# A change to a kernel

A Trainium2 kernel in Tile. Each change is traced through the code before it is run; then its result is given, and at the end why.

## The inputs

The reference program's inputs, by name, type and shape:

~~~text
x: float32 [4, 512, 256]
ctx_2048: float32 [4, 1024, 512]
mask_S_fk1: float32 [512]
mask_S_fk0: float32 [512]
L0_xattn_Wq: float32 [256, 1024]
L0_xattn_Wk: float32 [512, 1024]
L0_xattn_Wv: float32 [512, 1024]
L0_xattn_Wo: float32 [1024, 256]
L0_xattn_bo: float32 [256]
L0_xattn_token_indices_A: int32 [2]
L0_xattn_token_indices_B: int32 [2]
L1_xattn_wq: float32 [256, 256]
L1_xattn_wk: float32 [512, 64]
L1_xattn_wv: float32 [512, 64]
L1_xattn_wo: float32 [256, 256]
L1_xattn_norm_w: float32 [256]
L2_xattn_Wq: float32 [256, 1024]
L2_xattn_Wk: float32 [512, 1024]
L2_xattn_Wv: float32 [512, 1024]
L2_xattn_Wo: float32 [1024, 256]
L2_xattn_bo: float32 [256]
L2_xattn_token_indices_A: int32 [2]
L2_xattn_token_indices_B: int32 [2]
L3_xattn_Wq: float32 [256, 1024]
L3_xattn_Wk: float32 [512, 1024]
L3_xattn_Wv: float32 [512, 1024]
L3_xattn_Wo: float32 [1024, 256]
L3_xattn_bo: float32 [256]
L3_xattn_token_indices_A: int32 [2]
L3_xattn_token_indices_B: int32 [2]
~~~

## The kernel

This version passes the check below. Parts that the changes do not touch are left out, as marked.

~~~python
from contextlib import ExitStack
import concourse.bass as bass
import concourse.tile as tile
from concourse import mybir
from concourse.masks import make_identity
from concourse._compat import with_exitstack
FP = mybir.dt.float32
BF = mybir.dt.bfloat16
I32 = mybir.dt.int32
AF = mybir.ActivationFunctionType
ALU = mybir.AluOpType
AX = mybir.AxisListType
PSUM = bass.MemoryType.PSUM
P = 128
B, S, C = 4, 512, 256
T, CT = 1024, 512
NI = S // P
NT = T // P
KC = C // P
KT = CT // P
EPS = 1e-5
SUPPRESS = 20.0
class Group:
    def __init__(self, **kw):
        self.__dict__.update(kw)
        self.masked = self.l != 1
        self.rows = [slice(64 * j, 64 * (j + 1)) for j in range(2)]
        self.name = f"{self.l}_{self.b}_{self.u}"
def units(b):
    out = []
    for l in range(4):
        for u in range(8):
            out.append(
                Group(l=l, b=b, u=u, p=u, r=u // 2, h=u % 2, first=u == 0, last=u == 7)
            )
    return out
MASKED_TURNS = (
# ... lines 38 to 40 left out
GROUPED_TURNS = (
# ... lines 42 to 44 left out
def order():
    streams = [units(0) + units(2), units(1) + units(3)]
    steps = []
    for turns in zip(MASKED_TURNS, GROUPED_TURNS):
        steps.append([None if s == "." else streams[int(s)].pop(0) for s in turns])
        assert all(g is None or g.masked == (n == 0) for n, g in enumerate(steps[-1]))
    assert not any(streams)
    return steps
@with_exitstack
def kernel_body(ctx: ExitStack, tc: tile.TileContext, a: dict, out: bass.AP):
    nc = tc.nc
    def pool(name, **kw):
        return ctx.enter_context(tc.tile_pool(name=name, bufs=1, **kw))
    sb = pool("sb")
    ps = pool("ps", space=PSUM)
    def t_(shape, tag, name, bufs=1, dtype=FP):
        return sb.tile(shape, dtype, tag=tag, name=name, bufs=bufs)
    ps_all = ps.tile([P, 8, S], FP, tag="ps", name="ps")
    given_back = dict.fromkeys(range(8), 0)
    returns = [0]
    class Place:
        def __init__(self, width=2, beside=None):
            free = given_back
            if width == 2:
                at = min(
                    (n for n in range(0, 8, 2) if n in free and n + 1 in free),
                    key=lambda n: max(free[n], free[n + 1]),
                )
            else:
                at = min(free, key=lambda n: free[n] + (2 if n ^ 1 in free else 0))
                if beside and beside.banks[0] ^ 1 in free:
                    at = beside.banks[0] ^ 1
            self.banks = range(at, at + width)
            for n in self.banks:
                del free[n]
            self.ap = ps_all[:, at : at + width, :].rearrange("p n q -> p (n q)")
        def back(self):
            returns[0] += 1
            for n in self.banks:
                given_back[n] = returns[0]
    st_all = t_([P, 15, 2 * S], "st", "st")
    ACC, TOP = 12, 14
    def st_slot(n):
        return st_all[:, n, :]
    def ring(n):
        return st_slot(n % 12)
    ctx.enter_context(tc.manual_schedule())
    ident = t_([P, P], "ident", "ident")
    make_identity(nc, ident)
# ... lines 94 to 104 left out
    )
    nc.vector.tensor_scalar(row16[:, 1:2], row16[:, 0:1], -1.0, None, ALU.mult)
    def one_row(j):
        t = ident[:, j : j + 1]
        return t
# ... lines 110 to 119 left out
    aug_q = t_([P, S], "aug_q", "aug_q", dtype=BF)
    aug_k = {}
    MASKED = (0, 2, 3)
    NX = 4 * len(MASKED)
    FAR = 4.0 * T
    rank = t_([P, NX], "rank", "rank")
    key_rows = {}
    def order_keys():
# ... lines 128 to 140 left out
        nc.tensor.matmul(tok_all, lhsT=ones, rhs=tok_f, start=True, stop=True)
        def room(n, k=NX):
            return st_slot(ACC)[:, n * 256 : n * 256 + k]
        def square(n):
            return room(n, NX * NX).rearrange("p (j i) -> p j i", i=NX)
        def of_j(t):
            return t.rearrange("p (j o) -> p j o", o=1).to_broadcast([P, NX, NX])
        def of_i(t):
            return t.rearrange("p (o i) -> p o i", o=1).to_broadcast([P, NX, NX])
        tok, valid, first, far = (t_([P, NX], n, n) for n in ("tok", "valid", "first", "far"))
        pos, key = t_([P, NT], "pos", "pos"), t_([P, NT], "key", "key")
        col, some = t_([P, 1], "col", "col"), t_([P, 4], "some", "some")
        before = square(0)
# ... lines 154 to 185 left out
        nc.vector.reduce_sum(key, beyond, axis=AX.X)
# ... lines 187 to 201 left out
        def st_tile(name, shape, _n=[9]):
            _n[0] += 1
            return st_slot(_n[0] // 2)[:, _n[0] % 2 * S :][:, 0 : shape[1]]
# ... lines 205 to 225 left out
    def make_keys():
        key = st_slot(ACC + 1)[:, 0:P]
# ... lines 228 to 230 left out
        for i, l in enumerate(MASKED):
# ... lines 232 to 239 left out
            nc.vector.tensor_scalar(at[0], at[0], part[:, 3:4], None, ALU.mult)
            aug_k[l] = t_([P, P], f"aug_k{l}", f"aug_k{l}", dtype=BF)
            nc.vector.scalar_tensor_tensor(
                aug_k[l], at[1], part[:, 4:5], at[0], ALU.mult, ALU.add
            )
    columns = {}
    def load_column(name):
        t = t_([P, KC], "col" + name, "col" + name)
        nc.sync.dma_start(out=t, in_=a[name].rearrange("(k p) -> p k", p=P))
        columns[name] = t
# ... lines 250 to 252 left out
    def new_state(l, b):
        x_at[l, b] = x_free.pop(0)
        xs[l, b] = x_all[:, x_at[l, b]]
        return xs[l, b]
    def drop_state(l, b):
        x_free.append(x_at[l, b])
    A11, A12, S3, A22, S1, S2, S4 = range(7)
    def of_context(b, i):
        return ctx_t[b][:, 2 * i : 2 * i + 2, :]
    def on_pool(out_, one, other, op):
        nc.gpsimd.tensor_tensor(out_, one, other, op)
    def combine_context(b):
        x = lambda i: of_context(b, i)
        on_pool(x(S1), x(S3), x(A22), ALU.add)
        on_pool(x(S2), x(S1), x(A11), ALU.subtract)
        on_pool(x(S4), x(A12), x(S2), ALU.subtract)
    def combine_context_last(b):
        on_pool(of_context(b, S3), of_context(b, S3), of_context(b, A11), ALU.subtract)
    def load_parts(b, first):
        at_slot = [-1]
        def raw_tile(name, shape):
            if not first:
                return t_(list(shape), "stage", name)
            at_slot[0] += 1
            return st_slot(at_slot[0]).rearrange("p (i c) -> p i c", i=shape[1])
        def part_x():
            raw = raw_tile(f"xraw{b}", (P, NI, C))
            nc.sync.dma_start(out=raw, in_=a["x"][b].rearrange("(i p) c -> p i c", p=P))
            def rest():
                x = new_state(0, b)
                w = Place()
                m = w.ap
                for kc in range(KC):
                    for i in range(NI):
                        nc.tensor.transpose(
                            m[:, kc * S + i * P : kc * S + (i + 1) * P],
                            raw[:, i, kc * P : (kc + 1) * P], ident,
                        )
                return lambda: (nc.scalar.copy(x, m.rearrange("p (k q) -> p k q", q=S)), w.back())
            return rest
        def part_ctx(n):
# ... lines 294 to 296 left out
            for i in range(2):
                nc.gpsimd.indirect_dma_start(
                    out=raw[:, i, :], out_offset=None,
                    in_=a["ctx_2048"].rearrange("b t c -> (b t) c"),
                    in_offset=bass.IndirectOffsetOnAxis(
                        ap=key_rows[b][:, 2 * n + i : 2 * n + i + 1], axis=0
                    ),
                )
            def rest():
                w = Place()
                m = w.ap
                for k in range(KT):
                    for i in range(2):
                        nc.tensor.transpose(
                            m[:, (2 * k + i) * P : (2 * k + i + 1) * P],
                            raw[:, i, k * P : (k + 1) * P], ident,
                        )
                def evacuate():
                    half, at = n // 2, 2 * P * (n % 2)
                    nc.scalar.copy(
                        ctx_t[b][:, 4 * half : 4 * half + 4, at : at + 2 * P],
                        m.rearrange("p (k q) -> p k q", q=2 * P),
                    )
                    w.back()
                    if n == 3:
                        combine_context(b)
                        if not first:
                            combine_context_last(b)
                return evacuate
            return rest
        context = [lambda n=n: part_ctx(n) for n in range(4)]
        return [part_x] + context if first else context + [part_x]
    def w_tile(g, n, kk, bufs):
        return t_([P, kk, P], f"w{n}", f"w{n}_{g.name}", bufs=bufs)
    def load_grouped_kv(g, n):
        w = w_tile(g, "1", KT, 1)
        nc.gpsimd.memset(w, 0.0)
        for k in range(KT):
            nc.sync.dma_start(
                out=w[:, k, :].rearrange("p (g d) -> p g d", d=32)[:, :, 0:16],
                in_=a[f"L1_xattn_w{n}"][k * P : (k + 1) * P, :].rearrange("p (g d) -> p g d", d=16),
            )
        return w
    def load_pair(kind, q, w=None):
        g = masked[2 * q]
        if w is None:
            w = t_([P, KT, 2 * P], "w2", f"w{kind}_{g.name}")
        nc.sync.dma_start(
            out=w,
            in_=a[f"L{g.l}_xattn_W{kind}"][:, g.p * P : (g.p + 2) * P].rearrange("(k p) c -> p k c", p=P),
        )
        weights[kind, q] = w
    weights = {}
    def combine_weights(kind, q):
        w = weights[kind, q]
        t = t_([P, 3, 2, P], "t2", f"t{kind}_{masked[2 * q].name}")
        b11, b12, b21, b22 = (
            w[:, 2 * i : 2 * i + 2, j * P : (j + 1) * P] for i in range(2) for j in range(2)
        )
        t3, t2, t4 = (t[:, i] for i in range(3))
        on_pool(t3, b12, b22, ALU.subtract)
        on_pool(b12, b12, b11, ALU.subtract)
        on_pool(t2, b22, b12, ALU.subtract)
        on_pool(t4, b21, t2, ALU.subtract)
        weights[kind, q] = [b11, b12, b21, b22, t2, t3, t4]
# ... lines 362 to 378 left out
    def load_o(g):
        if g.masked or g.h == 1:
            g.wo = t_([P, C], "wo", f"wo_{g.name}", bufs=3)
        if g.masked:
            nc.sync.dma_start(out=g.wo, in_=a[f"L{g.l}_xattn_Wo"][g.p * P : (g.p + 1) * P, :])
        elif g.h == 1:
            nc.gpsimd.memset(g.wo, 0.0)
            for i in range(4):
                at = 64 * i + 16 * g.r
                nc.sync.dma_start(out=g.wo[32 * i : 32 * i + 16, :], in_=a["L1_xattn_wo"][at : at + 16, :])
    gq = {}
    def k_plain(g, n, w, b, j):
        if n == 0:
            g.kt = t_([P, T], "kt", f"kt_{g.name}", bufs=2)
        place = Place(1)
        m = place.ap
        for k in range(KT):
            nc.tensor.matmul(
                m, lhsT=w[:, k, j * P : (j + 1) * P], rhs=ctx_t[b][:, 4 * n + k, :],
                start=(k == 0), stop=(k == KT - 1),
            )
        return lambda: (nc.scalar.copy(g.kt[:, n * 512 : (n + 1) * 512], m), place.back())
    def pair_products(kind, q):
        pair_of = masked[2 * q : 2 * q + 2]
        b = pair_of[0].b
        b11, t1, b21, b22, t2, t3, t4 = weights[kind, q]
        u2, u3 = (t_([P, S], n, f"{n}_{kind}_{pair_of[0].name}") for n in ("u2", "u3"))
        def to(j, half):
            g = pair_of[j]
            return (g.kt if kind == "k" else g.vt)[:, half * S : (half + 1) * S]
        def product(i, w, out_, then):
            place = Place(1)
            m = place.ap
            x = of_context(b, i)
            if kind == "k":
                for k in range(2):
                    nc.tensor.matmul(m, lhsT=w[:, k, :], rhs=x[:, k, :], start=k == 0, stop=k == 1)
            else:
                for t in range(4):
                    cols = slice(t * P, (t + 1) * P)
                    for k in range(2):
                        nc.tensor.matmul(
                            m[:, cols], lhsT=x[:, k, cols], rhs=w[:, k, :], start=k == 0, stop=k == 1
                        )
            def done():
                nc.scalar.copy(out_, m)
                place.back()
                then()
            return done
        def add(one, other):
            on_pool(one, one, other, ALU.add)
        def p1():
            for j, g in enumerate(pair_of):
                if kind == "k":
                    g.kt = t_([P, T], "kt", f"kt_{g.name}", bufs=2)
                else:
                    g.v = t_([P, NT, P], "v", f"v_{g.name}", bufs=2)
                    g.vt = g.v.rearrange("p t q -> p (t q)")
            return product(A11, b11, u2, lambda: None)
        def p2():
            return product(A12, b21, to(0, 0), lambda: add(to(0, 0), u2))
        def p6():
            return product(S2, t2, to(1, 0), lambda: add(u2, to(1, 0)))
        def p7():
            return product(S3, t3, u3, lambda: add(u3, u2))
        def p4():
            return product(A22, t4, to(0, 1), lambda: add(to(0, 1), u3))
        def p5():
            return product(
                S1, t1, to(1, 1), lambda: (add(u2, to(1, 1)), add(to(1, 1), u3))
            )
        def p3():
            return product(S4, b22, to(1, 0), lambda: add(to(1, 0), u2))
        return [(1.75, p) for p in (p1, p2, p6, p7, p4, p5, p3)]
    def grouped_terms(half, part):
        blocks = ((A11,), (A12,)) if half == 0 else ((A11, S3), (A22,))
        return [(2 * x + k, 2 * part + k) for x in blocks[part] for k in range(2)]
# ... lines 456 to 463 left out
        for half in range(2):
# ... lines 465 to 478 left out
    def v_begin(g, n):
        if n == 0:
            g.v = t_([P, NT, P], "v1", f"v_{g.name}")
        g.v_place = Place(1)
        v_quarter(g, n, 0)
    def v_quarter(g, n, half):
        m = g.v_place.ap
        terms = grouped_terms(n, 0) + grouped_terms(n, 1)
        for t in range(2 * half, 2 * half + 2):
            for i, (x, k) in enumerate(terms):
                nc.tensor.matmul(
                    m[:, t * P : (t + 1) * P],
                    lhsT=ctx_t[g.b][:, x, t * P : (t + 1) * P], rhs=g.wv[:, k, :],
                    start=(i == 0), stop=(i == len(terms) - 1),
                )
# ... lines 494 to 497 left out
        def evacuate():
            nc.scalar.copy(g.v[:, 4 * n : 4 * n + 4, :], m.rearrange("p (t q) -> p t q", q=P))
            w.back()
            if not g.masked:
                v = g.v.rearrange("p t (g d) -> p t g d", d=32)
                nc.scalar.copy(
                    v[:, 4 * n : 4 * n + 4, :, 16:17],
                    ones[:, 0:16].rearrange("p (t g o) -> p t g o", t=4, o=1),
                )
        return evacuate
    def project_q(g):
# ... lines 509 to 516 left out
        for k in range(KC):
            nc.tensor.matmul(m, lhsT=g.wq[:, k, :], rhs=x[:, k, :], start=(k == 0), stop=(k == KC - 1))
        if g.masked and g.last:
            drop_state(g.l, g.b)
        def evacuate():
            if g.masked:
                nc.scalar.mul(g.qt, m, 0.125)
            else:
                for h in range(2):
                    here, there = (slice(64 * i, 64 * (i + 1)) for i in (h, 1 - h))
                    nc.scalar.mul(g.qts[h][here, :], m[here, :], 0.25)
                    nc.scalar.dma_start(out=g.qts[h][there, :], in_=g.qts[h][here, :])
            w.back()
        return evacuate
    def reciprocal_rows(out_, in_, room):
        turned = room[:, 0:S]
        short = t_([P, S // 32, 1], "short", f"short{len(turns)}")
        turns.append(0)
        nc.vector.transpose(turned, in_)
        nc.vector.reciprocal(short, turned.rearrange("p (c r) -> p c r", r=32)[:, :, 0:1])
        nc.vector.transpose(
            out_.rearrange("p (c r) -> p c r", r=32), short.to_broadcast([P, S // 32, 32])
        )
    turns = []
    def norm_square(b):
        gq[b, "xn"] = t_([P, KC, S], "xn", f"xn{b}")
        nc.scalar.activation(gq[b, "xn"], xs[1, b], AF.Square)
    def rms_norm(b, room):
        x, xn, nw = xs[1, b], gq[b, "xn"], columns["L1_xattn_norm_w"]
        w = Place(1)
        m = w.ap
        for k in range(KC):
            nc.tensor.matmul(m, lhsT=ones, rhs=xn[:, k, :], start=(k == 0), stop=(k == KC - 1))
        def evacuate():
            inv = t_([P, S], "stage", f"inv{b}")
            nc.scalar.activation(inv, m, AF.Sqrt, bias=eps, scale=1.0 / C)
            w.back()
            reciprocal_rows(inv, inv, room)
            for k in range(KC):
                nc.vector.scalar_tensor_tensor(
                    xn[:, k, :], x[:, k, :], nw[:, k : k + 1], inv, ALU.mult, ALU.mult
                )
        return evacuate
    def maxima_pair(g, i):
        for odd, w in enumerate(logits_pair(g, i)):
            if i == 0 and odd == 0:
                nc.scalar.copy(g.mx, w.ap)
            else:
                nc.vector.tensor_tensor(g.mx, g.mx, w.ap, ALU.max)
            w.back()
    def logits_pair(g, i):
        ws = [Place(), Place()]
        for odd in range(2):
            for j in range(2):
                rows = slice(64 * odd + 32 * j, 64 * odd + 32 * (j + 1))
                nc.tensor.matmul(
                    ws[odd].ap[:, j * S : (j + 1) * S], lhsT=g.kt[rows, i * P : (i + 1) * P],
                    rhs=g.qt[rows, :], start=True, stop=True,
                )
        return ws
    def lower_queries(g):
        w = Place(1)
        m = w.ap
        for n in range(NI):
            for c in range(4):
                column = NI * (c % 2) + n
                nc.tensor.matmul(
                    m[32 * c : 32 * (c + 1), n * P : (n + 1) * P],
                    lhsT=g.mcol[:, column : column + 1].to_broadcast([P, 32]), rhs=ident,
                    start=True, stop=True,
                )
        nc.vector.scalar_tensor_tensor(g.qt, m, row16[:, 1:2], g.qt, ALU.mult, ALU.add)
        w.back()
    def exponentials_pair(g, i):
        for odd, w in enumerate(logits_pair(g, i)):
            nc.scalar.activation(g.st[2 * i + odd], w.ap, AF.Exp)
            w.back()
    def scores(g, within):
        g.st = [ring(NT * g.n + t) for t in range(NT)]
        g.mx = st_slot(ACC + g.n % 2)
        g.mx_place = Place()
        for t in range(NT):
            w = Place() if t else g.mx_place
            m = w.ap
            keys = slice(t * P, (t + 1) * P)
            for j in range(2):
                nc.tensor.matmul(
                    m[:, j * S : (j + 1) * S], lhsT=g.kt[g.rows[j], keys], rhs=g.qt[g.rows[j], :],
                    start=True, stop=t > 0,
                )
            if t == 0:
                for j in range(2):
                    nc.tensor.matmul(
                        m[:, j * S : (j + 1) * S], lhsT=aug_k[g.l][g.rows[j], keys],
                        rhs=aug_q[g.rows[j], :], start=False, stop=True,
                    )
            nc.scalar.copy(g.st[t], m)
            if t:
                w.back()
                top = g.mx_place.ap
                nc.vector.tensor_tensor(top, top, g.st[t], ALU.max)
            if t == 5:
                within()
    def place_out(g, width=1, beside=None):
        g.place = Place(width, beside)
        g.po, g.psum = g.place.ap[:, 0:S], g.place.ap[:, S:]
    def attend(g, blocks=range(NT)):
        for t in blocks:
            for j in range(2):
                rows = g.rows[j]
                if not g.masked:
                    rows = slice(64 * g.h + 32 * j, 64 * g.h + 32 * (j + 1))
                at, first, last = rows, 0, NT - 1
                if not g.masked:
                    at = slice(64 * (t % 2) + 32 * j, 64 * (t % 2) + 32 * (j + 1))
                    first, last = t % 2, NT - 2 + t % 2
                nc.tensor.matmul(
                    g.po[at, :], lhsT=g.v[:, t, rows], rhs=g.st[t][:, j * S : (j + 1) * S],
                    start=(t == first), stop=(t == last),
                )
    def keep_even(g):
        if g.h == 0:
            gq[g.b, "o"] = t_([P, S], "o1", f"o1_{g.name}")
        nc.scalar.copy(gq[g.b, "o"][64 * g.h : 64 * (g.h + 1), :], g.po[0:64, :])
    def keep_odd(g):
        half = gq[g.b, "o"][64 * g.h : 64 * (g.h + 1), :]
        nc.vector.tensor_tensor(half, half, g.po[64:128, :], ALU.add)
        g.place.back()
    def sums_grouped(g):
        g.place = Place(1)
        g.psum = g.place.ap
        nc.tensor.matmul(
            g.psum, lhsT=sel.rearrange("p g d -> p (g d)"), rhs=gq[g.b, "o"], start=True, stop=True
        )
    def over_quarter(out_, of, op):
        nc.vector.tensor_reduce(
            out_, of.rearrange("p (b x) -> p b x", x=32), AX.X, op, apply_transpose=True
        )
    def over_keys(of, op):
        w = Place(1)
        quarter, half = w.ap[:, 0:32], w.ap[0:64, 32:64]
        other = t_([64, 32], "other", f"other{len(turns)}")
        turns.append(0)
        over_quarter(quarter, of, op)
        nc.vector.tensor_copy(other, quarter[64:128, :])
        nc.vector.tensor_tensor(half, quarter[0:64, :], other, op)
        nc.vector.tensor_copy(other[0:32, :], half[32:64, :])
        return half[0:32, :], other[0:32, :], w
    def max_columns(g):
        one, other, w = over_keys(g.mx, ALU.max)
        g.mcol = t_([P, 2 * NI], "mcol", f"mcol_{g.name}", bufs=3)
        one, other = (t.rearrange("x (c h) -> x h c", h=4) for t in (one, other))
        for h in range(4):
            nc.vector.tensor_tensor(
                g.mcol[32 * h : 32 * (h + 1), :], one[:, h, :], other[:, h, :], ALU.max
            )
        w.back()
    def max_everywhere(g):
        one, other, w = over_keys(g.mx_place.ap, ALU.max)
        every = t_([P, 2 * S // 32, 1], "every", f"every_{g.name}")
        for h in range(4):
            nc.vector.tensor_tensor(every[32 * h : 32 * (h + 1), :, 0], one, other, ALU.max)
        w.back()
        g.mb = g.mx_place.ap
        nc.vector.transpose(
            g.mb.rearrange("p (b r) -> p b r", r=32), every.to_broadcast([P, 2 * S // 32, 32])
        )
    def subtract(g, t):
        nc.vector.tensor_tensor(g.st[t], g.st[t], g.mb, ALU.subtract)
        if t == NT - 1:
            g.mx_place.back()
    def exponentials(g, t):
        st = g.st[t]
        nc.scalar.activation(st, st, AF.Exp)
        if t == 0:
            return
        g.acc = g.mx
        if t < g.now:
            if t < 2:
                running_sum(g, t)
            else:
                summed.append(lambda: running_sum(g, t))
    def attend_last(g):
        place_out(g, 2)
        parts_of = [g.st[t] for t in range(g.now, NT)] + [g.acc]
        def add(n):
            for j in range(2):
                nc.tensor.matmul(
                    g.psum[g.rows[j], :], lhsT=ones[:, 0:64], rhs=parts_of[n][:, j * S : (j + 1) * S],
                    start=(n == 0), stop=(n == NT - g.now),
                )
        for t in range(NT):
            for j in range(2):
                nc.tensor.matmul(
                    g.po[g.rows[j], :], lhsT=g.v[:, t, g.rows[j]], rhs=g.st[t][:, j * S : (j + 1) * S],
                    start=(t == 0), stop=(t == NT - 1),
                )
            if t >= g.now:
                add(t - g.now)
        add(NT - g.now)
        g.ot = t_([P, S], "ot", f"ot_{g.name}", bufs=3)
    def running_sum(g, t):
        nc.gpsimd.tensor_tensor(g.acc, g.st[0] if t == 1 else g.acc, g.st[t], ALU.add)
    def normalise_grouped(g, room):
        g.ot = t_([P, S], "ot", f"ot_{g.name}", bufs=3)
        reciprocal_rows(g.ot, g.psum, room)
        nc.vector.tensor_tensor(g.ot, gq[g.b, "o"], g.ot, ALU.mult)
        g.place.back()
    def reciprocal_sums(g):
        one, other, w = over_keys(g.acc, ALU.add)
        short = t_([P, S // 32, 1], "short", f"short_{g.name}")
        for h in range(4):
            cols = slice(h // 2 * S // 32, (h // 2 + 1) * S // 32)
            nc.vector.tensor_tensor(
                short[32 * h : 32 * (h + 1), :, 0], one[:, cols], other[:, cols], ALU.add
            )
        w.back()
        nc.vector.reciprocal(short, short)
        g.ot = t_([P, S], "ot", f"ot_{g.name}", bufs=3)
        nc.vector.transpose(
            g.ot.rearrange("p (c r) -> p c r", r=32), short.to_broadcast([P, S // 32, 32])
        )
    def normalise(g):
        reciprocal_sums(g)
        scale_out(g)
    def scale_out(g):
        nc.vector.tensor_tensor(g.ot, g.po, g.ot, ALU.mult)
        g.place.back()
    def project_out(g):
        x, acc = xs[g.l, g.b], xs.get((g.l + 1, g.b))
        opens = acc is None
        if opens:
            acc = new_state(g.l + 1, g.b)
        w = Place()
        m = w.ap
        for k in range(KC):
            nc.tensor.matmul(
                m[:, k * S : (k + 1) * S], lhsT=g.wo[:, k * P : (k + 1) * P], rhs=g.ot,
                start=True, stop=True,
            )
        y = m.rearrange("p (k q) -> p k q", q=S)
        def add_last(q):
            nc.vector.tensor_tensor(acc[:, :, q], y[:, :, q], acc[:, :, q], ALU.add)
        def add():
            if g is masked[-1]:
                for i in range(0, NI, 2):
                    add_last(slice(i * P, (i + 2) * P))
                    store(g.b, range(i, i + 2))
                left[g.b] = -1
            elif opens and g.masked:
                bo = columns[f"L{g.l}_xattn_bo"]
                for k in range(KC):
                    nc.vector.scalar_tensor_tensor(
                        acc[:, k, :], y[:, k, :], bo[:, k : k + 1], x[:, k, :], ALU.add, ALU.add
                    )
            else:
                nc.vector.tensor_tensor(acc, y, x if opens else acc, ALU.add)
            if opens and not g.masked:
                drop_state(g.l, g.b)
            w.back()
        left[g.b] -= 1
        return add
    def store(b, blocks=range(NI)):
        x = xs[4, b]
        o = t_([P, NI, C], "stage", f"out{b}_{blocks[0]}")
        w = Place()
        m = w.ap
        for n, i in enumerate(blocks):
            for k in range(KC):
                nc.tensor.transpose(
                    m[:, n * C + k * P : n * C + (k + 1) * P], x[:, k, i * P : (i + 1) * P], ident
                )
        count = len(blocks)
        (nc.vector.tensor_copy if blocks[0] else nc.scalar.copy)(
            o[:, 0:count, :], m[:, 0 : count * C].rearrange("p (i c) -> p i c", c=C)
        )
        if blocks[-1] == NI - 1:
            drop_state(4, b)
        w.back()
        nc.sync.dma_start(
            out=out[b].rearrange("(i p) c -> p i c", p=P)[:, blocks[0] : blocks[-1] + 1, :],
            in_=o[:, 0:count, :],
        )
    steps = order()
    masked = [g for g, _ in steps if g]
    step_of = {(g.l, g.b, g.u): n for n, both in enumerate(steps) for g in both if g}
    for n, g in enumerate(masked):
        g.n = n
    def at(n):
        return steps[n] if 0 <= n < len(steps) else (None, None)
    def masked_at(n):
        return masked[n] if n < len(masked) else None
    def head(g):
        return steps[step_of[1, g.b, 0]][1]
    def share(g):
        g.kt = head(g).kts[g.h]
        if g.h == 1:
            g.qt = steps[step_of[1, g.b, g.u - 1]][1].qts[1]
    parts = {}
    for b in range(B):
        first = next(g for g in masked if (g.b, g.l, g.u) == (b, 0, 0))
        for n, part_of in enumerate(load_parts(b, first.n == 0)):
            at_step = -1
            if first.n:
                before = masked[first.n - 2]
                at_step = step_of[before.l, before.b, before.u] - 5 + n
                if b > 1:
                    at_step = step_of[3, b - 2, 7] + (n if n < 4 else -1)
            parts.setdefault(at_step, []).append(part_of)
    def run(items):
        for _, w in items:
            done = w()
            if callable(done):
                done()
    order_keys()
    rests = [p() for p in parts[-1]]
    g0, g1 = masked[0:2]
    load_pair("k", 0, st_slot(TOP).rearrange("p (k c) -> p k c", c=2 * P))
    load_q(g0)
    load_pair("v", 0)
    load_masks()
    make_keys()
    first_k = weights["k", 0]
    rests[1:1] = [lambda: project_q(g0)]
    rests[4:4] = [lambda j=j: k_plain(masked[j], 0, first_k, g0.b, j) for j in range(2)]
    for w in rests + [lambda: k_plain(g0, 1, first_k, g0.b, 0)]:
        w()()
    load_q(g1)
    for l in (0, 2, 3):
        load_column(f"L{l}_xattn_bo")
    load_column("L1_xattn_norm_w")
    def keys(of):
        return [(1.7, lambda h=h, part=part: k_grouped(of, h, part)) for h in range(2) for part in range(2)]
    def values(of):
        return [(1.8, lambda h=h, part=part: part(of, h)) for h in range(2) for part in (v_begin, v_end)]
    summed = []
    attended = None
    attended_last = None
    count = 0
    ready = []
    left = {b: 32 - 4 for b in range(B)}
    for n in range(len(steps) + 2):
        g, lam = at(n)
        follows, coming = at(n + 1)
        soon = at(n + 2)[1]
        g1, attended = attended, g
        count += 1 if g else 0
        rests = [p() for p in parts.get(n, ())] if n >= 0 else []
        outs, ready = ready, []
        events = []
        late = []
        pairs = []
        def pass_events(us):
            while events and events[0][0] < us:
                events.pop(0)[1]()
        def behind_exponentials():
            pass_events(99.0)
            while late:
                late.pop(0)()
        def pair(i):
            if i == 0:
                behind_exponentials()
            maxima_pair(coming, i)
            if i == NT // 2 - 1:
                max_columns(coming)
        kind, q = None, None
        if g:
            kind, q = ("k", g.n // 2 + 1) if g.n % 2 else ("v", g.n // 2)
            if 2 * q >= len(masked):
                kind = None
            if masked_at(g.n + 2):
                load_q(masked_at(g.n + 2))
            if kind and n > 0:
                load_pair(kind, q)
        if g1:
            load_o(g1)
        for w in summed[:4]:
            w()
        if kind:
            combine_weights(kind, q)
        for w in summed[4:]:
            w()
        summed.clear()
        if attended_last:
            normalise(attended_last)
            outs = [attended_last] + outs
        attended_last = g1
        if coming:
            share(coming)
            coming.mx = st_slot(TOP)
        if lam:
            lam.st = [ring(NT * count + t % 4) for t in range(NT)]
            lam.v = head(lam).v
        queries = []
        for each in (follows, coming if coming and coming.first else None, soon):
            if each and each.masked and not (each.l and each.u == 0):
                queries.append(each)
            elif each and not each.masked and each.h == 0 and (each is coming or not each.first):
                queries.append(each)
        fill = [(1.7, lambda each=each: project_q(each)) for each in queries]
        of_outs = [(1.8, lambda each=each: project_out(each)) for each in outs]
        outs = []
        fill = fill + of_outs if lam else of_outs + fill
        if g1 and (g or lam):
            place_out(g1)
        if g:
            g.now = NT if masked_at(g.n + 1) else 2
            if g1:
                attend(g1, range(0, 4))
            scores(g, lambda: lower_queries(lam) if lam else None)
            max_everywhere(g)
        if lam:
            if g:
                for t in range(4):
                    subtract(g, t)
            for i in range(NT // 2):
                if g1:
                    blocks = range(4, 8) if g else range(NT)
                    attend(g1, blocks[2 * i : 2 * i + 2])
                if coming and not g:
                    pair(i)
                exponentials_pair(lam, i)
                if i:
                    if fill and (i > 1 or g):
                        run([fill.pop(0)])
                    if i == 1:
                        place_out(lam, 1, g1.place if g1 else None)
                    attend(lam, range(2 * i - 2, 2 * i))
            if fill:
                run([fill.pop(0)])
            attend(lam, range(6, 8))
            keep_even(lam)
            late.append(lambda: keep_odd(lam))
        elif g1 and g:
            attend(g1, range(4, 8))
        elif g1:
            attend_last(g1)
            adds = [w() for _, w in fill]
            fill = []
            reciprocal_rows(g1.ot, g1.psum, g1.mx)
            scale_out(g1)
            for add in adds:
                add()
            ready.append(g1)
            attended_last = None
        if n == 0:
            run([(3.4, lambda: k_plain(masked[1], 1, first_k, g.b, 1))])
            combine_context_last(g.b)
        if g:
            for t in range(NT):
                if not lam:
                    events.append((2.0 + 1.2 * t, lambda t=t: subtract(g, t)))
                elif t > 3:
                    events.append((0.0, lambda t=t: subtract(g, t)))
                events.append(
                    ((0.2 + 1.06 * t if lam else 6.3 + 1.22 * t), lambda t=t: exponentials(g, t))
                )
            events.sort(key=lambda e: e[0])
        if coming and (g or not lam):
            pairs += [((6.5 if lam else 13.5 if g else 0.0) + 2.5 * i, i) for i in range(NT // 2)]
        if kind:
            made = pair_products(kind, q)
            if len(fill) > 1 and not lam and not coming:
                made[-1:-1] = [fill.pop()]
            fill += made
        if soon and soon.first:
            fill += keys(soon)
        if follows and follows.l and follows.u == 0:
            fill.append((1.7, lambda: project_q(follows)))
        if soon and soon.first:
            def norm():
                behind_exponentials()
                norm_square(soon.b)
                return rms_norm(soon.b, st_slot(TOP))
            fill.append((1.7, norm))
        fill += [(1.0, rest) for rest in rests]
        if coming and coming.first:
            fill += values(coming)
        now = 0.0
        for us, w in fill:
            while pairs and pairs[0][0] <= now:
                pair(pairs.pop(0)[1])
                now += 1.0
                pairs = [(max(at, now + 1.6), i) for at, i in pairs]
            done = w()
            now += us
            if callable(done):
                pass_events(now)
                done()
        while pairs:
            pair(pairs.pop(0)[1])
        behind_exponentials()
        if coming and not follows:
            lower_queries(coming)
        if lam and lam.h == 1:
            sums_grouped(lam)
            normalise_grouped(lam, st_slot(TOP))
            ready.append(lam)
        third = at(n + 3)[1]
        if third and third.first:
            third.wk = load_grouped_kv(third, "k")
        if third and third.h == 0:
            load_q(third)
        if soon and soon.first:
            soon.wv = load_grouped_kv(soon, "v")
        if coming:
# ... lines 1023 to 1027 left out
def kernel(**inputs):
# ... lines 1029 to 1032 left out
    from concourse.bass_utils import run_bass_kernel_spmd as _run
    nc = _bacc.Bacc("TRN2", target_bir_lowering=False, num_devices=1)
    arrays, args = {}, {}
    for name, value in inputs.items():
        v = _np.ascontiguousarray(value)
        arrays[f"in_{name}_dram"] = v
        args[name] = nc.dram_tensor(
            f"in_{name}_dram", v.shape, _mybir.dt.from_np(v.dtype), kind="ExternalInput"
        ).ap()
    out = nc.dram_tensor("out_0_dram", (B, S, C), _mybir.dt.float32, kind="ExternalOutput").ap()
    with _tile.TileContext(nc) as tc:
# ... lines 1044 to 1047 left out
~~~

## The check

Each version is built for the chip and then run in the instruction-level simulator with its race detector on. The run must end, and the outputs must be finite and agree with the reference within bounds. A version can fail by a data race, a semaphore race, a deadlock, NaN or inf, wrong values, a read of memory that it has not written, or a refusal by the build. The simulator fills memory that was never written with NaN and refuses most reads of bytes that still belong to an earlier tile. Tile gives a tile its slot at its first write; tiles of one tag take their slots in the order in which the code first writes them, while other ready work may be reordered; a deadlock over slots is found when the kernel is built. The race detector takes semaphore waits and drains, with what follows from them, as order. Queue order serves between TensorE's matmuls and transposes, except in the row-tile case below; on another engine it does not order a compute instruction's write after an earlier compute instruction's read, whatever the distance. It also counts as data races, when nothing orders them, two engines on one PSUM bank and 32-partition quadrant, reads included; two matmuls from different row tiles of one tiling mode into one bank and quadrant; and two Pool instructions in which different Q7 cores both read or both write the same 16 partitions, the cores being counted from each operand's start partition. A wait on an engine's compute instruction covers its earlier compute instructions. Most reads of SBUF or PSUM bytes last written under another tensor's name are refused, padding included.

## Change 1, to the kernel above

~~~diff
--- before.py
+++ after.py
@@ -63,25 +63,29 @@
     given_back = dict.fromkeys(range(8), 0)
     returns = [0]
     class Place:
-        def __init__(self, width=2, beside=None):
+        def __init__(self, width=1, near=False):
             free = given_back
-            if width == 2:
-                at = min(
-                    (n for n in range(0, 8, 2) if n in free and n + 1 in free),
+            if near:
+                low = min(
+                    (n for n in free if n % 2 == 0 and n + 1 in free),
                     key=lambda n: max(free[n], free[n + 1]),
                 )
+                self.banks = [low, low + 1]
+                self.flat = ps_all[:, low : low + 2, :].rearrange("p n q -> p (n q)")
             else:
-                at = min(free, key=lambda n: free[n] + (2 if n ^ 1 in free else 0))
-                if beside and beside.banks[0] ^ 1 in free:
-                    at = beside.banks[0] ^ 1
-            self.banks = range(at, at + width)
+                self.banks = sorted(sorted(free, key=lambda n: free[n])[:width])
+            low, high = self.banks[0], self.banks[-1]
+            self.half = [ps_all[:, n, :] for n in self.banks]
+            self.ap = ps_all[:, low : high + 1 : max(high - low, 1), :] if width > 1 else self.half[0]
+            assert len(self.banks) == max(width, 1 + near)
             for n in self.banks:
                 del free[n]
-            self.ap = ps_all[:, at : at + width, :].rearrange("p n q -> p (n q)")
-        def back(self):
+        def back(self, late=0):
             returns[0] += 1
             for n in self.banks:
-                given_back[n] = returns[0]
+                given_back[n] = returns[0] + late
+    def halves(t):
+        return t.rearrange("p (j q) -> p j q", j=2)
     st_all = t_([P, 15, 2 * S], "st", "st")
     ACC, TOP = 12, 14
     def st_slot(n):
@@ -280,8 +284,8 @@
             nc.sync.dma_start(out=raw, in_=a["x"][b].rearrange("(i p) c -> p i c", p=P))
             def rest():
                 x = new_state(0, b)
-                w = Place()
-                m = w.ap
+                w = Place(near=True)
+                m = w.flat
                 for kc in range(KC):
                     for i in range(NI):
                         nc.tensor.transpose(
@@ -303,8 +307,8 @@
                     ),
                 )
             def rest():
-                w = Place()
-                m = w.ap
+                w = Place(near=True)
+                m = w.flat
                 for k in range(KT):
                     for i in range(2):
                         nc.tensor.transpose(
@@ -558,19 +562,20 @@
                 )
         return evacuate
     def maxima_pair(g, i):
+        mx = halves(g.mx)
         for odd, w in enumerate(logits_pair(g, i)):
             if i == 0 and odd == 0:
-                nc.scalar.copy(g.mx, w.ap)
+                nc.scalar.copy(mx, w.ap)
             else:
-                nc.vector.tensor_tensor(g.mx, g.mx, w.ap, ALU.max)
+                nc.vector.tensor_tensor(mx, mx, w.ap, ALU.max)
             w.back()
     def logits_pair(g, i):
-        ws = [Place(), Place()]
+        ws = [Place(2), Place(2)]
         for odd in range(2):
             for j in range(2):
                 rows = slice(64 * odd + 32 * j, 64 * odd + 32 * (j + 1))
                 nc.tensor.matmul(
-                    ws[odd].ap[:, j * S : (j + 1) * S], lhsT=g.kt[rows, i * P : (i + 1) * P],
+                    ws[odd].half[j], lhsT=g.kt[rows, i * P : (i + 1) * P],
                     rhs=g.qt[rows, :], start=True, stop=True,
                 )
         return ws
@@ -589,37 +594,39 @@
         w.back()
     def exponentials_pair(g, i):
         for odd, w in enumerate(logits_pair(g, i)):
-            nc.scalar.activation(g.st[2 * i + odd], w.ap, AF.Exp)
+            nc.scalar.activation(halves(g.st[2 * i + odd]), w.ap, AF.Exp)
             w.back()
-    def scores(g, within):
-        g.st = [ring(NT * g.n + t) for t in range(NT)]
-        g.mx = st_slot(ACC + g.n % 2)
-        g.mx_place = Place()
-        for t in range(NT):
-            w = Place() if t else g.mx_place
-            m = w.ap
+    def scores(g, blocks, within=None):
+        for t in blocks:
+            if t == 0:
+                g.st = [ring(NT * g.n + t) for t in range(NT)]
+                g.mx = st_slot(ACC + g.n % 2)
+                w = g.mx_place = Place(near=True)
+            else:
+                w = Place(2)
             keys = slice(t * P, (t + 1) * P)
             for j in range(2):
                 nc.tensor.matmul(
-                    m[:, j * S : (j + 1) * S], lhsT=g.kt[g.rows[j], keys], rhs=g.qt[g.rows[j], :],
+                    w.half[j], lhsT=g.kt[g.rows[j], keys], rhs=g.qt[g.rows[j], :],
                     start=True, stop=t > 0,
                 )
             if t == 0:
                 for j in range(2):
                     nc.tensor.matmul(
-                        m[:, j * S : (j + 1) * S], lhsT=aug_k[g.l][g.rows[j], keys],
+                        w.half[j], lhsT=aug_k[g.l][g.rows[j], keys],
                         rhs=aug_q[g.rows[j], :], start=False, stop=True,
                     )
-            nc.scalar.copy(g.st[t], m)
-            if t:
+                nc.scalar.copy(g.st[t], w.flat)
+            else:
+                nc.scalar.copy(halves(g.st[t]), w.ap)
                 w.back()
-                top = g.mx_place.ap
+                top = g.mx_place.flat
                 nc.vector.tensor_tensor(top, top, g.st[t], ALU.max)
-            if t == 5:
+            if t == 5 and within:
                 within()
-    def place_out(g, width=1, beside=None):
-        g.place = Place(width, beside)
-        g.po, g.psum = g.place.ap[:, 0:S], g.place.ap[:, S:]
+    def place_out(g, width=1):
+        g.place = Place(width)
+        g.po, g.psum = g.place.half[0], g.place.half[-1]
     def attend(g, blocks=range(NT)):
         for t in blocks:
             for j in range(2):
@@ -661,23 +668,22 @@
         nc.vector.tensor_copy(other, quarter[64:128, :])
         nc.vector.tensor_tensor(half, quarter[0:64, :], other, op)
         nc.vector.tensor_copy(other[0:32, :], half[32:64, :])
-        return half[0:32, :], other[0:32, :], w
+        w.back(late=4)
+        return half[0:32, :], other[0:32, :]
     def max_columns(g):
-        one, other, w = over_keys(g.mx, ALU.max)
+        one, other = over_keys(g.mx, ALU.max)
         g.mcol = t_([P, 2 * NI], "mcol", f"mcol_{g.name}", bufs=3)
         one, other = (t.rearrange("x (c h) -> x h c", h=4) for t in (one, other))
         for h in range(4):
             nc.vector.tensor_tensor(
                 g.mcol[32 * h : 32 * (h + 1), :], one[:, h, :], other[:, h, :], ALU.max
             )
-        w.back()
     def max_everywhere(g):
-        one, other, w = over_keys(g.mx_place.ap, ALU.max)
+        one, other = over_keys(g.mx_place.flat, ALU.max)
         every = t_([P, 2 * S // 32, 1], "every", f"every_{g.name}")
         for h in range(4):
             nc.vector.tensor_tensor(every[32 * h : 32 * (h + 1), :, 0], one, other, ALU.max)
-        w.back()
-        g.mb = g.mx_place.ap
+        g.mb = g.mx_place.flat
         nc.vector.transpose(
             g.mb.rearrange("p (b r) -> p b r", r=32), every.to_broadcast([P, 2 * S // 32, 32])
         )
@@ -723,14 +729,13 @@
         nc.vector.tensor_tensor(g.ot, gq[g.b, "o"], g.ot, ALU.mult)
         g.place.back()
     def reciprocal_sums(g):
-        one, other, w = over_keys(g.acc, ALU.add)
+        one, other = over_keys(g.acc, ALU.add)
         short = t_([P, S // 32, 1], "short", f"short_{g.name}")
         for h in range(4):
             cols = slice(h // 2 * S // 32, (h // 2 + 1) * S // 32)
             nc.vector.tensor_tensor(
                 short[32 * h : 32 * (h + 1), :, 0], one[:, cols], other[:, cols], ALU.add
             )
-        w.back()
         nc.vector.reciprocal(short, short)
         g.ot = t_([P, S], "ot", f"ot_{g.name}", bufs=3)
         nc.vector.transpose(
@@ -741,20 +746,19 @@
         scale_out(g)
     def scale_out(g):
         nc.vector.tensor_tensor(g.ot, g.po, g.ot, ALU.mult)
-        g.place.back()
+        g.place.back(late=6)
     def project_out(g):
         x, acc = xs[g.l, g.b], xs.get((g.l + 1, g.b))
         opens = acc is None
         if opens:
             acc = new_state(g.l + 1, g.b)
-        w = Place()
-        m = w.ap
+        w = Place(2)
         for k in range(KC):
             nc.tensor.matmul(
-                m[:, k * S : (k + 1) * S], lhsT=g.wo[:, k * P : (k + 1) * P], rhs=g.ot,
+                w.half[k], lhsT=g.wo[:, k * P : (k + 1) * P], rhs=g.ot,
                 start=True, stop=True,
             )
-        y = m.rearrange("p (k q) -> p k q", q=S)
+        y = w.ap
         def add_last(q):
             nc.vector.tensor_tensor(acc[:, :, q], y[:, :, q], acc[:, :, q], ALU.add)
         def add():
@@ -779,8 +783,8 @@
     def store(b, blocks=range(NI)):
         x = xs[4, b]
         o = t_([P, NI, C], "stage", f"out{b}_{blocks[0]}")
-        w = Place()
-        m = w.ap
+        w = Place(near=True)
+        m = w.flat
         for n, i in enumerate(blocks):
             for k in range(KC):
                 nc.tensor.transpose(
@@ -853,6 +857,7 @@
     attended = None
     attended_last = None
     count = 0
+    ready_sums = []
     ready = []
     left = {b: 32 - 4 for b in range(B)}
     for n in range(len(steps) + 2):
@@ -897,10 +902,17 @@
         for w in summed[4:]:
             w()
         summed.clear()
-        if attended_last:
-            normalise(attended_last)
-            outs = [attended_last] + outs
-        attended_last = g1
+        before, attended_last = attended_last, g1
+        if before:
+            outs = [before] + outs
+        summed_up, ready_sums = ready_sums, []
+        def normalise_before():
+            for w in summed_up:
+                w()
+            if before:
+                normalise(before)
+        if not g:
+            normalise_before()
         if coming:
             share(coming)
             coming.mx = st_slot(TOP)
@@ -917,18 +929,26 @@
         of_outs = [(1.8, lambda each=each: project_out(each)) for each in outs]
         outs = []
         fill = fill + of_outs if lam else of_outs + fill
+        if g:
+            g.now = NT if masked_at(g.n + 1) else 2
+            scores(g, range(0, 4))
+            normalise_before()
         if g1 and (g or lam):
             place_out(g1)
         if g:
-            g.now = NT if masked_at(g.n + 1) else 2
             if g1:
                 attend(g1, range(0, 4))
-            scores(g, lambda: lower_queries(lam) if lam else None)
+            scores(g, range(4, 8), lambda: lower_queries(lam) if lam else None)
             max_everywhere(g)
+        made = pair_products(kind, q) if kind else []
         if lam:
             if g:
                 for t in range(4):
                     subtract(g, t)
+            small = fill[: len(queries)] + made[: 2 - len(queries)]
+            made = made[max(2 - len(queries), 0) :]
+            large = of_outs
+            fill = []
             for i in range(NT // 2):
                 if g1:
                     blocks = range(4, 8) if g else range(NT)
@@ -936,15 +956,16 @@
                 if coming and not g:
                     pair(i)
                 exponentials_pair(lam, i)
+                if i == 1:
+                    place_out(lam)
                 if i:
-                    if fill and (i > 1 or g):
-                        run([fill.pop(0)])
-                    if i == 1:
-                        place_out(lam, 1, g1.place if g1 else None)
                     attend(lam, range(2 * i - 2, 2 * i))
-            if fill:
-                run([fill.pop(0)])
+                    if i < 3 and small:
+                        run([small.pop(0)])
+            for each in large[:1] + small:
+                run([each])
             attend(lam, range(6, 8))
+            fill += large[1:]
             keep_even(lam)
             late.append(lambda: keep_odd(lam))
         elif g1 and g:
@@ -975,7 +996,6 @@
         if coming and (g or not lam):
             pairs += [((6.5 if lam else 13.5 if g else 0.0) + 2.5 * i, i) for i in range(NT // 2)]
         if kind:
-            made = pair_products(kind, q)
             if len(fill) > 1 and not lam and not coming:
                 made[-1:-1] = [fill.pop()]
             fill += made
@@ -1010,7 +1030,7 @@
             lower_queries(coming)
         if lam and lam.h == 1:
             sums_grouped(lam)
-            normalise_grouped(lam, st_slot(TOP))
+            ready_sums.append(lambda lam=lam: normalise_grouped(lam, st_slot(TOP)))
             ready.append(lam)
         third = at(n + 3)[1]
         if third and third.first:
~~~

### Trace

1. The diff, hunk by hunk.
- `Place`: default width 2 becomes 1. `near=True` takes an aligned pair and adds `flat`. Width 2 takes any two banks, with `half` per bank and a stepped `ap`. `back(late)` biases the choice. `halves` is new.
- `part_x`, `part_ctx` and `store` use `near`/`flat`.
- `maxima_pair`, `logits_pair` and `exponentials_pair` use two `Place(2)` and 3-D views.
- `scores` takes `blocks`; `mx_place` is near. `place_out` uses halves.
- `over_keys` returns its bank before the last reads; its callers lose `w.back()`.
- `scale_out` uses late=6. `project_out` uses `Place(2)`, with `y = w.ap`.
- Main loop: `normalise_before` is deferred behind `scores(g, range(0, 4))`; `ready_sums` defers `normalise_grouped`; `made` is formed earlier; `small`/`large` reorder the fill.

2. Stepped view. `ps_all[:, low : high + 1 : max(high - low, 1), :]` with banks 1,4 is 1:5:3, so 1 and 4. Banks 2,3 give 2:4:1, so 2 and 3. Banks 0,7 give 0:8:7, so 0 and 7. The shape is always [128,2,512]. `halves(g.st[t])` is also [128,2,512], and `y[:, k, :]` and `y[:, :, q]` match `acc`. Each matmul writes one `half`, 512 fp32, exactly one bank. The largest step is 7*512 = 3584 elements, within the 16-bit step field. The partition dimension stays dim 0, as the Trainium skill's SBUF page asks. `ps_all` is one tensor, so no foreign name is read.

3. Can the allocator run dry (`min` of nothing, or the assert)? At the start of a masked step the holders are `before.place` (1) and a possible `sums_grouped` bank (1). The previous `mx_place` went back at subtract 7, and `keep_odd` ran in `behind_exponentials`. Two single banks spoil at most two of four aligned pairs, so `Place(near=True)` finds one. Held is now 4, and blocks 1..3 need 2 each, returned at once. `normalise_before` frees the sums bank, takes 1 of 5 free, then frees the other old bank.

4. The count continues: `place_out(g1)` makes mx 2 + g1 1 = 3. In `scores(4..8)`, 2 banks are used at a time; `lower_queries` runs after t=5's return. Grouped loop: i=0 needs 4 of 5, i=1 needs 4 of 5, then `place_out(lam)` makes 4 held. At i=2 and i=3, `ws = [Place(2), Place(2)]` needs 4 of 4: exact, and it fits. `small` and `large` items run with their `done` at once, needing 1 or 2 of 4.

5. Near places in the fill: mx holds an aligned pair, while g1 and lam hold one bank each. The three other pairs lose at most two, so `part_x` and `part_ctx` get one. The first maxima pair calls `behind_exponentials`, leaving g1 plus perhaps a V bank: 6 free for 4. In `add()` for `masked[-1]`, the scattered `w` spoils two pairs at most; `store` has another. In `attend_last`, `Place(2)` plus one pending `project_out` is 4 of 8. Banks never run out on the printed lines.

6. `w.back(late=4)` precedes the reads of `half[0:32, :]`. Could another writer enter? `back` is build-time bookkeeping. In `max_columns`, `max_everywhere` and `reciprocal_sums` no `Place` is made before those reads are traced, so a later writer of the bank depends on them through the same `ps_all`. Each reader has `one` in PSUM and `other` in SBUF, so only one tensor input comes from PSUM.

7. Scores now precede `attend(g1, range(0, 4))`; is g1's data overwritten? For masked n, `g.st[0..3]` lies at 8n..8n+3 mod 12, while g1 holds 8n-8..8n-1. Example n=2: g takes 4..7 first, g1 has 8,9,10,11,0,1,2,3. No overlap. `g.st[4..7]` takes 8..11 = `g1.st[0..3]`, written by `scores(g, range(4, 8), ...)` after the attend. The previous step's lam used 8*count = 16, so slots 4..7, fully attended last step.

8. Lam at n=2: count 3, slots 0..3 = `g1.st[4..7]`. At i=0 `attend(g1)` reads blocks 4,5 before `exponentials_pair` writes slots 0,1; i=1 does the same for 2,3. At i=2 slots 0,1 are rewritten, after `attend(lam, range(0, 2))` at i=1. At i=3, slots 2,3 come after attend 2..4. The last attend is 6..8. Closed.

9. Deferred `normalise(before)`: `before.acc` is `st_slot(ACC + before.n % 2)`, the same slot as `g.mx`. Does `scores` write it? It only names `g.mx`; the first write is `running_sum` from the exponentials, after `normalise_before`. `summed` still runs at the top of the step. The projections of `before` run only after the normalisation in both branches.

10. Deferred `normalise_grouped`: it reads `gq[b,"o"]` and the sums bank, and writes TOP. Tag `o1` has one slot; the next `keep_even` comes after `normalise_before`, so the slot wait points backward. TOP's next user is `pair(...)`, also later; the maxima of the previous step were consumed by `max_columns`. `lambda lam=lam` binds the right group. Tag `ot` holds at most two when a third is written, and it has 3 slots.

11. `made[: 2 - len(queries)]` with three queries would slice to -1 and duplicate products. Can that occur? Three needs `coming.first` and `soon.h == 0`. The single `o1` slot, written by both halves of a pair, requires h=1 to follow h=0 with no other pair between. The turn strings are left out, but that layout in the printed code leaves two at most.

12. At most products p1 and p2 move into the lam loop. p1 writes `u2`; p2 writes `to(0, 0)`. For kind "v" at even n, the slots hold v of n-2 and n-1. `g1.v` is still read by `attend(g1, 6..8)`, though p2's new tile takes n-2's slot, finished last step. p6, which needs `g1.v`'s slot, stays in the later fill. For kind "k", all `scores(g)` reads of kt are traced already. Weights were combined earlier, and p1/p2 use A11 and A12 without S3.

13. Row tiles: `logits_pair` has four 32-row tiles in four different banks; `scores` has its two 64-row tiles in two banks, and its aug matmuls keep each row tile in its bank. Every reuse passes through a ScalarE or VectorE reader that the next matmul must wait for, so queue order alone is not relied on. The `first_mm` clear of any group stays inside a bank that nobody else holds, so scattered banks do not break accumulation.

14. Project order: `large[1:]` stands first in the later fill, ahead of `project_q(follows)` at a layer start and the norm, so the state is complete when read. In a step with lam, `drop_state` in the queries still precedes `new_state` in the projections.

15. Left-out lines: `k_grouped`, `project_q` and `order_keys` may call `Place` with the old default; their widths cannot be seen, and the verdict does not rest on them. The riskiest access is `g.st[4..7]` over g1's slots together with the four-bank demand at i=2. The first is closed by `attend(g1, range(0, 4))` standing between the two `scores` calls, the second by 4 held plus 4 taken. No fault was found; the forecast is a pass.

Verdict before the run: it passes the check (chance of passing: 83 in 100).

### Result

The version passed the check. It also gave the right result on a Trainium2 chip.

## Why change 1 passed

A near version produced NaN or inf:

~~~text
NonfiniteError: short_0_1_3_3385 has 32704 nonfinite elements, 49.90234375%
~~~

From that version to this one:

~~~diff
--- before.py
+++ after.py
@@ -920,5 +920,4 @@
             lam.st = [ring(NT * count + t % 4) for t in range(NT)]
             lam.v = head(lam).v
-            lam.room = ring(NT * count)
         queries = []
         for each in (follows, coming if coming and coming.first else None, soon):
@@ -1032,5 +1031,5 @@
         if lam and lam.h == 1:
             sums_grouped(lam)
-            ready_sums.append(lambda lam=lam: normalise_grouped(lam, lam.room))
+            ready_sums.append(lambda lam=lam: normalise_grouped(lam, st_slot(TOP)))
             ready.append(lam)
         third = at(n + 3)[1]
~~~

The delicate place is the scratch of the deferred `normalise_grouped`. At a step with `g`, `scores(g, range(0, 4))` now runs before `normalise_before()`, and `reciprocal_rows` writes `room[:, 0:S]`.

The near version fixed `lam.room = ring(NT * count)` in the earlier step. After a masked group n, `count` is n + 1, so that slot is `ring(NT * g.n)` of the next group: its `g.st[0]`, just written. The transposed sums replace the j = 0 half of those logits. The row maximum does not cover them, since block 0 enters it through `mx_place` in PSUM. `exponentials` then works on wrong logits, and `g.acc` carries the result into `short`. The message counts the broadcast read, which follows `nc.vector.reciprocal(short, short)`; how the values become nonfinite there is not shown.

The message fits. `short_0_1_3` belongs to a masked group. 32704 at 49.90234375% makes 65536 elements, the size of `short.to_broadcast([P, S // 32, 32])`. That is 1022 of 2048 entries, against 1024 for one half j.

Here the room is `st_slot(TOP)`, slot 14, outside the twelve-slot ring. The earlier maxima there were already consumed by `max_columns`, and `pair` writes TOP only after `normalise_before()`, on both paths. Before the change the normalisation ran at the end of its own step, ahead of the next scores. The deciding rule comes from the code: scratch must be dead where the deferred call is traced.

The trace in hindsight. The forecast was right. Step 10 decided it: the room is TOP, its maxima are consumed, and `pair(...)` comes later. Step 10 did not compare TOP with the ring slots, and left out `rms_norm(soon.b, st_slot(TOP))`, which is also traced after the deferred call. Step 15 ranked other accesses as riskiest; recounted, its slots (`g.st[4..7]` is 8..11 at n=2) and its 4 + 4 banks hold. Step 11 holds without the left-out turn strings: three queries need `coming.first` and `soon.h == 0`, two `h == 0` groups in successive steps, which the single `o1` slot rules out in a version that builds. Step 15 left the widths in `k_grouped`, `project_q` and `order_keys` open. The pass settles that the build finds banks for all of them.

To carry over. When a call with a scratch operand is deferred past the next step's writes, recompute the scratch slot at the place where the call now runs. A ring index from the old step's counter can name the next group's fresh data.
